# A change to a kernel

A Trainium2 kernel in raw Bass. Each change is traced through the code before it is run; then its result is given, and at the end why.

## The inputs

The reference program's inputs, by name, type and shape:

~~~text
L0_attn_x: float32 [4, 1024, 128]
L0_attn_ln_gamma: float32 [128]
L0_attn_ln_beta: float32 [128]
L0_attn_w_qkv: float32 [128, 384]
L0_attn_b_qkv: float32 [384]
L0_attn_w_out: float32 [128, 128]
L0_attn_b_out: float32 [128]
L0_ffn_W_fc: float32 [512, 128]
L0_ffn_W_proj: float32 [128, 512]
L1_attn_Wq: float32 [128, 128]
L1_attn_bq: float32 [128]
L1_attn_Wk: float32 [128, 128]
L1_attn_bk: float32 [128]
L1_attn_Wv: float32 [128, 128]
L1_attn_bv: float32 [128]
L1_attn_Wo: float32 [128, 128]
L1_attn_bo: float32 [128]
L1_ffn_cn_w1: float32 [128, 128]
L1_ffn_cn_b1: float32 [128]
L1_ffn_cn_w2: float32 [128, 64]
L1_ffn_cn_b2: float32 [64]
L1_ffn_cn_w3: float32 [64, 32]
L1_ffn_cn_b3: float32 [32]
L1_ffn_cn_w4: float32 [32, 1]
L1_ffn_cn_b4: float32 [1]
L1_ffn_gc_w1: float32 [128, 64]
L1_ffn_gc_b1: float32 [64]
L1_ffn_gc_w2: float32 [64, 32]
L1_ffn_gc_b2: float32 [32]
L1_ffn_gc_w3: float32 [32, 1]
L1_ffn_gc_b3: float32 [1]
L1_ffn_adaptive_range: float32 [1]
~~~

## The kernel

This version passes the check below. Parts that the changes do not touch are left out, as marked.

~~~python
from contextlib import ExitStack
import numpy as np
import concourse.bass as bass
from concourse import mybir
F32 = mybir.dt.float32
# ... lines 6 to 11 stand in the diff
P = 128
B, T, C = 4, 1024, 128
H, D = 16, 8
N = B * T
NT = N // P
BT = T // P
HALF = 512
HT = HALF // P
G = 4
# ... lines 21 to 41 left out
    "b3": [P, 1], "g1": [C, H1], "g2": [H1, H2], "g3": [H2, 1], "gb1": [H1, 1], "gb2": [H2, 1],
    "scalars": [P, 3],
}
# ... lines 45 to 67 stand in the diff
def after_first(eng, count, body):
    body(0)
# ... lines 70 to 81 left out
        ins = nc.tensor.matmul(out[c:c + COLUMN, :], weight[:, c:c + COLUMN], rows, start=start, stop=stop, tile_position=(0, c))
    return ins
class Chain:
    def __init__(self, eng, sem, base=0):
        self.eng, self.sem, self.base, self.n = eng, sem, base, 0
    def mark(self, ins):
        self.n += 1
        ins.then_inc(self.sem, 1)
    def wait(self):
        self.eng.wait_ge(self.sem, self.base + self.n)
    def after(self, ins):
        self.mark(ins)
        self.wait()
# ... lines 95 to 101 left out
RING = 4
CUT = HALF // 2
SLOTS = 3
PER = BT * NG * 2
W9 = D + 1
WX = 3 * W9
KN = 32
# ... lines 109 to 111 left out
def build(nc, a):
    x_t = a["L0_attn_x"].rearrange("b (t p) c -> p (b t) c", p=P)
    out_t = a["out"].rearrange("b (t p) c -> p (b t) c", p=P)
    with ExitStack() as ctx:
        def sb(name, shape, dt=F32):
            return ctx.enter_context(nc.sbuf_tensor(name, shape, dt))
# ... lines 118 to 137 left out
        for name in ("x_first", "x_second", "x_rest", "cn_zeroed", "cn_in", "zeroed", "made", "stored00", "stored01", "stored02",
                     "stored03", "stored10", "stored11", "wo_in", "w1_in", "ext_kept"):
            s[name] = ctx.enter_context(nc.semaphore(name))
        s["staged"] = [[ctx.enter_context(nc.semaphore(f"staged{n}{gp}")) for gp in range(2)] for n in range(2)]
        with ExitStack() as ctx0:
            def sb0(name, shape, dt=F32):
                return ctx0.enter_context(nc.sbuf_tensor(name, shape, dt))
# ... lines 145 to 212 left out
def v_columns(v_ps, vt, bv, hf, s2):
    def by_head(ap):
        return ap.rearrange("p t (g s j d) -> p (t g) s j d", g=2, s=2, j=G)[:, :, s2, :, :]
    at = 2 * W9 * s2
    return (vt[:, HT * hf:HT * hf + HT, :, :, at:at + D].rearrange("p t g j d -> p (t g) j d"),
            by_head(v_ps[:, :].rearrange("p (t c) -> p t c", c=C)), by_head(bv[:, :, :]))
def spread(pool, s, b):
    for s2 in range(2):
        by_head = s["xn"][:, BT * b:BT * b + BT, :].rearrange("p t (g s j d) -> p (t g) s j d", g=2, s=2, j=G)[:, :, s2, :, :]
        at = 2 * W9 * s2
        ins = pool.tensor_copy(s["vt"][b % 2][:, :, :, :, at:at + D].rearrange("p t g j d -> p (t g) j d"), by_head)
    return ins
def prologue(nc, a, s, x_t):
    M = 2 * B
    with ExitStack() as ctx:
        def sb(name, shape, dt=F32):
# ... lines 229 to 235 stand in the diff
        fc, proj = sb("fc", [P, FC, C]), sb("proj", [P, FF])
        ext_bf = [sb(f"ext_bf{side}", [3 * H, T], BF16) for side in range(2)]
# ... lines 238 to 244 left out
        parts, ext = s["early"] + s["parts"], s["ext"]
# ... lines 246 to 259 left out
        with nc.Block() as block:
            @block.sync
            def _(sp):
# ... lines 263 to 290 left out
                for m in range(M - 2):
# ... lines 292 to 297 left out
                    if m == 3:
                        sp.wait_ge(ext_rdy, 1)
                        sp.dma_start(s["q_ext"][1].rearrange("r (b t) -> r b t", b=B),
                                     ext[0][0:3 * H, :].rearrange("r (o t) -> r o t", o=1).broadcast_to([3 * H, B, T])).then_inc(s["ext_kept"], 16)
                        sp.wait_ge(ext_rdy, 2)
                        sp.dma_start(s["k_ext"], ext[1][0:3 * H, :]).then_inc(s["ext_kept"], 16)
            @block.gpsimd
            def _(pool):
                constants_on_pool(nc, pool, s)
                pool.memset(s["head_of"][:, :], 0.0).then_inc(headed, 1)
                pool.wait_ge(headed, 1)
                for d in range(D):
                    pool.affine_select(out=s["head_of"][:, 0:H], in_=s["head_of"][:, 0:H], compare_op=ALU.not_equal, fill=1.0,
                                       base=-d, pattern=[[-D, H]], channel_multiplier=1).then_inc(headed, 1)
                    pool.wait_ge(headed, d + 2)
                pool.memset(s["cn"]["w3"][:, :], 0.0).then_inc(s["cn_zeroed"], 1)
                for n in range(2):
                    for s2 in range(2):
                        at = 2 * W9 * s2 + D
                        ins = pool.memset(s["vt"][n][:, :, :, :, at:at + 1], 1.0)
                ins.then_inc(v_preset, 1)
                pool.wait_ge(ext_in, 32)
                for z in range(2):
                    pool.tensor_copy(ext[z][0:3 * H, :], ext_bf[z][:, :]).then_inc(ext_rdy, 1)
                pool.wait_ge(rooted, 1)
                for m in range(6, M):
                    for t in range(HT):
                        n = HT * m + t
                        ins = pool.tensor_scalar(hs[:, n, :], s["x"][:, n, :], s["mean"][:, n:n + 1], rstd[:, 0, n:n + 1],
                                                 ALU.subtract, ALU.mult)
                    ins.then_inc(hs_late, 1)
            @block.scalar
            def _(act):
# ... lines 331 to 374 left out
            def _(dve):
# ... lines 376 to 402 left out
                def low_of(m, z):
                    hf = m % 2
                    dve.wait_ge(squared, 2 * m + z + 1)
                    nc.vector.scalar_tensor_tensor(parts[m % 4][:, z, 1, :], pq[hf][z][:, :], b_col[:, z:z + 1],
                                                   parts[m % 4][:, z, 0, :].bitcast(F32), ALU.add, ALU.subtract).then_inc(lo_rdy, 1)
                def peak_of(b):
                    dve.wait_ge(norm_ps, 2 * b + 2)
                    nc.vector.reduce_max(norms[:, b:b + 1], pn[:, :], axis=AX.X).then_inc(norm_in, 1)
# ... lines 411 to 414 left out
                for k in range(ROOT_STEPS):
                    root(0, BT, k)
                    ch.wait()
# ... lines 418 to 430 left out
                for k in range(ROOT_STEPS):
                    root(BT, FIRST, k)
                    spread_of(FIRST + k, FIRST + k + 1)
                    ch.wait()
# ... lines 435 to 443 left out
                for k in range(ROOT_STEPS):
                    root(FIRST, NT, k)
                    if k == 2:
                        dve.wait_ge(bv_in, 16)
# ... lines 448 to 453 stand in the diff
                ratios()
                normalized(5)
                for m in range(2, M):
# ... lines 457 to 463 stand in the diff
                        dve.wait_ge(misc_ps, 4 + hf)
                        if hf == 0:
                            dve.wait_ge(v_zero, 1)
                            dve.wait_ge(v_preset, 1)
                        for s2 in range(2):
                            dst, src, add = v_columns(misc, s["vt"][0], s["bv0"], hf, s2)
                            ins = nc.vector.tensor_tensor(dst, src, add, ALU.add)
# ... lines 471 to 482 left out
            def _(pe):
# ... lines 484 to 493 left out
                def norms_of(m):
# ... lines 495 to 498 left out
                    for z in range(2):
                        at = 2 * KN * hf + KN * z
# ... lines 501 to 537 left out
                            n = HT * (m - 5) + t
                            ins = nc.tensor.matmul(misc[:, t * C:(t + 1) * C], s["y"][:, n, :], w0[:, 2, :], start=True, stop=True)
                        ins.then_inc(misc_ps, 1)
# ... lines 541 to 547 stand in the diff
        def sb(name, shape, dt=F32):
            return ctx.enter_context(nc.sbuf_tensor(f"m{layer}_{name}", shape, dt))
        sem = Semaphores(nc, s["ctx"], f"m{layer}_")
# ... lines 551 to 561 left out
        copied, scored, limited, reduced, base_in, split, turned, row_in, out, again, early = (sem(x) for x in (
            "copied", "scored", "limited", "reduced", "base_in", "split", "turned", "row_in", "out", "again", "early"))
        def unit(b, gp, gs, qt):
            return b * (NG * BT) + gs * BT + qt + 2 * BT * gp
        with nc.Block() as block:
            @block.sync
            def _(sp):
                with sp.If(sp.value_load(s["flag"][0:1, 0:1], min_val=0, max_val=1) > 0):
                    sp.dma_start(base[:, :, :], a["q_shift"][layer]).then_inc(base_in, 16)
                    if layer == 0:
                        keep_last(sp, s, [early, early])
                        sp.wait_ge(early, 64)
                    for n in range(2 * (2 - layer)):
                        sp.wait_ge(s[f"stored{layer}{n}"], 32 * B if layer else 32 * (2 - n // 2))
                    for gp in range(1 + layer):
                        sp.wait_ge(s["staged"][layer][gp], 16 * LOADS)
                    with sp.Fori(0, B) as b:
                        for gp in range(2):
                            sp.wait_ge(used[gp], START + b)
                            load_pair(sp, s, layer, b, gp, staged[gp])
                    sp.wait_ge(row_in, START + NT)
                    sp.dma_start(s["q_ext"][layer], rows[:, :]).then_inc(out, 16)
                    sp.wait_ge(out, 16)
                    for gp in range(2):
                        load_pair(sp, s, layer, 0, gp, again)
                    sp.wait_ge(again, 2 * 16 * LOADS)
                with sp.Else():
                    sp.nop()
            @block.tensor
            def _(pe):
                with pe.If(pe.value_load(s["flag"][0:1, 0:1], min_val=0, max_val=1) > 0):
                    with pe.Fori(0, B) as b:
                        for gp in range(2):
                            with pe.Fori(0, 2) as gs:
                                with pe.Fori(0, BT) as qt:
                                    pe.wait_ge(copied, unit(b, gp, gs, qt) + 1)
                                    for i in range(G):
                                        part = slice(STACK * i, STACK * i + STACK)
                                        for k0 in range(0, T, HALF):
                                            ins = nc.tensor.matmul(sc[i][:, k0:k0 + HALF], q_now[part, :], k_now[part, k0:k0 + HALF],
                                                                   start=True, stop=True)
                                    ins.then_inc(scored, 1)
                    with pe.Fori(0, NT) as t:
                        pe.wait_ge(split, 6)
                        pe.wait_ge(row_in, START + t)
                        nc.tensor.transpose(sc[0][:, 0:P // 2].bitcast(BF16),
                                            parts[:, bass.ds(t, 1), :, :].rearrange("p o r h -> p (o r h)"),
                                            s["ident_bf"][:, :]).then_inc(turned, 1)
                with pe.Else():
                    pe.nop()
            @block.vector
            def _(dve):
                with dve.If(dve.value_load(s["flag"][0:1, 0:1], min_val=0, max_val=1) > 0):
# ... lines 615 to 623 left out
                    with dve.Fori(0, B) as b:
                        for gp in range(2):
                            with dve.Fori(0, 2) as gs:
                                with dve.Fori(0, BT) as qt:
# ... lines 628 to 630 left out
                                    group = bass.ds(gs + 2 * gp, 1)
                                    nc.vector.tensor_copy(q_now[:, :], q_st[:, group, bass.ds(qt * P, P)].rearrange("p o t -> p (o t)"))
                                    nc.vector.tensor_copy(k_now[:, :], k_st[:, group, :].rearrange("p o t -> p (o t)")).then_inc(copied, 1)
                                    dve.wait_ge(scored, now + 1)
                                    for i in range(G):
                                        source = sc[i]
                                        if causal:
# ... lines 638 to 640 left out
                                            nc.vector.tensor_tensor(masked[:, :], sc[i][:, :], allowed[:, bass.ds(qt * -P + (T - P), T)],
                                                                    ALU.add).then_inc(limited, 1)
# ... lines 643 to 670 left out
    work.update(stats=sb("stats", [P, HT, 6]), moments=sb("moments", [P, HT, 2]))
    return work
def half_norm_op(nc, chain, s, work, first, k):
# ... lines 674 to 677 left out
    chain.wait()
# ... lines 679 to 682 left out
        ins = nc.vector.tensor_scalar_add(work["var"][:, :], moments[:, :, 1], EPS)
    else:
        ins = root_step(nc, k - HT - 2, *(work[x][:, :] for x in ("var", "fix", "root", "rstd")))
# ... lines 686 to 688 left out
        ins = nc.vector.tensor_scalar(s["xs1"][:, HT * hf + n, :], s["x"][:, first + n, :], work["moments"][:, n, 0:1],
                                      work["rstd"][:, n:n + 1], ALU.subtract, ALU.mult)
# ... lines 691 to 731 left out
def first_attention(nc, a, s):
    S = B * PER
    ENDS = 2 * 2
    STEP_END = PER // ENDS
# ... lines 736 to 738 left out
        return next(n for n, one in enumerate(fills) if one[0:3] == (kind, b, hf))
    def pieces_at(pair):
        return [(n, kind, b, hf, pairs.index(pair), len(pairs)) for n, (kind, b, hf, pairs) in enumerate(fills)
                if pair in pairs]
    def place(t):
        b, r = divmod(t, PER)
        gp, r = divmod(r, 2 * STEP_END)
        qh, r = divmod(r, STEP_END)
        gs, kt = divmod(r, BT)
        return b, gp, qh, gs, kt
# ... lines 749 to 755 stand in the diff
        hidden = [own[:, f, :] for f in range(FC)]
        on, xs1, norms = s["on"], s["xs1"], s["norms1"]
# ... lines 758 to 760 left out
        mem = [s["ext"][0][:, HALF * n:HALF * n + HALF].rearrange("p (t c) -> p t c", c=C) for n in range(2)]
        count = sb("count", [P, HT, C])
        th = [s["ext"][1][:, HALF * hf:HALF * hf + HALF].rearrange("p (t c) -> p t c", c=C) for hf in range(2)]
        square = [sb(f"square{hf}", [P, 2, HALF], BF16) for hf in range(2)]
        work = half_norm_tiles(sb)
        scores = [ctx.enter_context(nc.psum_tensor(f"a0_sc{n}", [P, 2, HALF], F32)) for n in range(SLOTS)]
        o_ps = ctx.enter_context(nc.psum_tensor("a0_o", [P, HALF], F32))
        side = ctx.enter_context(nc.psum_tensor("a0_side", [P, HALF], F32))
        side_tiles = side[:, :].rearrange("p (t c) -> p t c", c=C)
        staged = s["staged"][0]
        scored, expd, pv_done = sem("scored"), sem("expd"), sem("pv_done")
# ... lines 772 to 781 left out
        with nc.Block() as block:
            @block.sync
            def _(sp):
                def load(b, gp):
                    last = PER * (b - 1) + 2 * STEP_END * (gp + 1) - 1
                    sp.wait_ge(scored, 2 * last + 2)
# ... lines 788 to 797 left out
                for name, slots, wait in (("L0_attn_w_out", s["wo_x"], s["wo_in"]), ("L1_attn_Wo", s["wo_x1"], s["w1_in"])):
                    by_slot = a[name].rearrange("(u j d) c -> j u d c", u=4, j=G)
                    for j in range(G):
                        sp.dma_start(slots[32 * j:32 * j + 32, :], by_slot[j]).then_inc(wait, 16)
# ... lines 802 to 821 left out
            def _(act):
                for t in range(S):
                    b, gp, qh, gs, kt = place(t)
                    if t >= RING:
                        act.wait_ge(pv_done, t - RING + 1)
                    for pair in range(2):
                        unit = 2 * t + pair
                        act.wait_ge(scored, unit + 1)
                        nc.scalar.activation(probs[t % RING][:, 2 * pair:2 * pair + 2, :], scores[unit % SLOTS][:, :, :],
                                             ACT.Exp).then_inc(expd, 1)
                    for hf, at in ((0, 42), (1, 62)):
                        if t % PER == at:
                            act.wait_ge(spiked, SPIKE_OPS * (2 * b + hf + 1))
                            nc.scalar.activation(th[hf][:, :, :], s["y"][:, tiles(b, hf), :], ACT.Tanh,
                                                 scale=GATE_SCALE).then_inc(th_rdy, 1)
            @block.gpsimd
            def _(pool):
                def update(b, hf):
                    pool.wait_ge(side_in, fill_index("mix", b, hf) + 1)
                    pool.wait_ge(gated, 2 * b + hf + 1)
                    pool.tensor_tensor(mix[hf][:, :, :], mix[hf][:, :, :], s["y"][:, tiles(b, hf), :], ALU.mult).then_inc(scaled, 1)
                    pool.wait_ge(scaled, 2 * b + hf + 1)
                    x = s["x"][:, tiles(b, hf), :]
                    pool.tensor_tensor(x, x, mix[hf][:, :, :], ALU.add).then_inc(updated, 1)
                def skips(b):
                    for hf in range(2):
                        pool.wait_ge(xs0_rdy, 2 * b + hf + 1)
                        skip = s["xn"][:, tiles(b, hf), :]
                        pool.tensor_tensor(skip, skip, s["bo"][:, 0:1, :].broadcast_to([P, HT, C]), ALU.add).then_inc(skip_rdy, 1)
                def squares(b, hf):
                    for f in range(FC):
                        pool.wait_ge(side_in, fill_index("fc", b, (hf, f)) + 1)
                        pool.tensor_tensor(hidden[f], hidden[f], hidden[f], ALU.mult).then_inc(hid_rdy, 1)
                def norm_squares(b, hf):
                    for z in range(2):
                        pool.wait_ge(side_in, fill_index("qk"[z], b, hf) + 1)
                        if b > 0:
                            pool.wait_ge(side_in, fill_index("norm", b - 1, hf) + 1)
                        high = parts[hf][:, z, 0, :].bitcast(F32)
                        pool.tensor_tensor(square[hf][:, z, :], high, high, ALU.mult).then_inc(sq_rdy, 1)
                for b in range(B):
                    if b > 0:
                        update(b - 1, 1)
                        skips(b)
                    squares(b, 0)
                    if b == 0:
                        pool.wait_ge(scaled_w, 1)
                        skips(b)
                    squares(b, 1)
                    if b > 0:
                        norm_squares(b - 1, 0)
                    update(b, 0)
                    if b > 0:
                        norm_squares(b - 1, 1)
            @block.vector
            def _(dve):
                ends, spike, norm1 = Chain(dve, end_link), Chain(dve, spiked), Chain(dve, ln1)
                def end(e):
                    t = turn[e % 2]
                    gp, hf = divmod(e % ENDS, 2)
                    dve.wait_ge(pv_done, STEP_END * e + STEP_END)
                    if e == 0:
                        dve.wait_ge(s["stored01"], 64)
                    nc.vector.transpose(t[:, :], o_ps[:, :]).then_inc(o_free, 1)
                    dve.wait_ge(o_free, e + 1)
                    gather(nc, ends, t[:, :], recip[:, :, :], s["gathered"][hf][:, :, :, :, :], gp)
                    if gp == 1:
                        ends.wait()
# ... lines 890 to 913 left out
                def extra(b, r):
# ... lines 915 to 939 left out
                    for hf, at, own in ((1, 6, b - 1), (0, 29, b)):
                        if 0 <= own < B and not (own == B - 1 and hf == 1):
                            first = BT * own + HT * hf
# ... lines 943 to 947 left out
                            if r == at + 2:
                                norm1.wait()
                                normed_half(nc, s, work, first, hf).then_inc(xs1_rdy, 1)
                def evacuate(n, kind, b, hf):
# ... lines 952 to 956 left out
                    elif kind == "y":
                        for t in range(HT):
                            at = BT * b + HT * hf + t
                            ins = nc.vector.tensor_scalar(s["y"][:, at, :], side_tiles[:, t, :], s["rho"][:, at:at + 1], None, ALU.mult)
                    elif kind == "v0":
                        if b >= 2:
                            dve.wait_ge(pv_done, PER * (b - 1))
                        for s2 in range(2):
                            dst, src, add = v_columns(side, vt[b % 2], s["bv0"], hf, s2)
# ... lines 966 to 993 left out
                nc.vector.memset(o_ps[:, :], 0.0).then_inc(o_clear, 1)
# ... lines 995 to 1002 left out
            def _(pe):
                pe.wait_ge(o_clear, 1)
                def score(t):
                    b, gp, qh, gs, kt = place(t)
# ... lines 1007 to 1009 left out
                    for unit in (2 * t, 2 * t + 1):
                        if unit >= SLOTS:
                            pe.wait_ge(expd, unit - SLOTS + 1)
                    for i in range(G):
# ... lines 1014 to 1016 left out
                        if i % 2 == 1:
                            ins.then_inc(scored, 1)
                def product(t, c0, c1):
                    b, gp, qh, gs, kt = place(t)
                    opens, closes = gs == 0 and kt == 0, gs == 1 and kt == BT - 1
                    if c0 == 0:
                        pe.wait_ge(expd, 2 * t + 2)
# ... lines 1024 to 1030 left out
                    if c1 == HALF:
                        ins.then_inc(pv_done, 1)
# ... lines 1033 to 1066 left out
                for pair in range(LAST):
                    if 2 * pair < S:
                        score(2 * pair)
                    if 0 <= 2 * pair - 1 - LAG < S:
# ... lines 1071 to 1073 left out
                    if 2 * pair < S:
                        score(2 * pair + 1)
# ... lines 1076 to 1082 stand in the diff
        return a[name].rearrange("(c o) -> c o", o=1)
    loads = [(cn["g1"][:, :], a["L1_ffn_gc_w1"]), (cn["g2"][:, :], a["L1_ffn_gc_w2"]),
# ... lines 1085 to 1087 left out
    for n, name in enumerate(("L1_ffn_cn_b4", "L1_ffn_gc_b3", "L1_ffn_adaptive_range")):
        loads.append((cn["scalars"][:, n:n + 1], column(name).broadcast_to([P, 1])))
# ... lines 1090 to 1104 left out
SIDE_DVE = ("mix31", "q30", "k30", "v30", "n30", "q31", "k31", "v31", "n31")
def middle(nc, a, s):
# ... lines 1107 to 1113 stand in the diff
        w1, w2, w3, w4, b1, b2, b3, g1, g2, g3, gb1, gb2, scalars = (s["cn"][name] for name in (
            "w1", "w2", "w3", "w4", "b1", "b2", "b3", "g1", "g2", "g3", "gb1", "gb2", "scalars"))
# ... lines 1116 to 1164 left out
        with nc.Block() as block:
            @block.sync
            def _(sp):
                for e in range(3, 6):
                    own = slice(WAYS * e + EXTRA, P, STACK)
                    sp.dma_start(s["k_st"][own, :, :].bitcast(F32),
                                 s["k_ext"][H * (e - 3):H * (e - 2), :].rearrange("(g j) t -> j g t", g=NG)).then_inc(ext_in, 16)
                    sp.dma_start(s["q_st"][own, :, :].bitcast(F32), s["one_ext"].rearrange("(g j) t -> j g t", g=NG)).then_inc(ext_in, 16)
                for hf in range(2):
                    sp.wait_ge(stored[hf], 32 * (B - 1))
                for gp in range(2):
                    load_pair(sp, s, 1, 0, gp, s["staged"][1][gp])
                for hf in range(2):
                    for z in range(2):
                        sp.wait_ge(side_dve, dve_count(f"{'qk'[z]}3{hf}"))
                        rows = (s["q_hl"][1], s["k_hl"][1])[z]
                        tok = slice(T * OWN + HALF * hf, T * OWN + HALF * hf + HALF)
                        sp.dma_start(rows[:, :, tok], parts[hf][:, z, :, :].bitcast(F32)).then_inc(stored[hf], 16)
                sp.wait_ge(ext_in, 16 * 6)
            @block.gpsimd
            def _(pool):
                def squares(hf):
                    for z in range(2):
                        pool.wait_ge(side_act, act_count(f"{'qk'[z]}3{hf}"))
                        high = parts[hf][:, z, 0, :].bitcast(F32)
                        pool.tensor_tensor(square[hf][:, z, :], high, high, ALU.mult).then_inc(sq_rdy, 1)
                squares(0)
                pool.wait_ge(side_act, act_count("xt31"))
                pool.tensor_copy(xt31, half(OWN, 1)).then_inc(saved, 1)
                for b in range(2):
                    spread(pool, s, b)
                squares(1)
            @block.scalar
            def _(act):
# ... lines 1199 to 1274 left out
            def _(dve):
# ... lines 1276 to 1365 left out
            def _(pe):
# ... lines 1367 to 1387 left out
                def last_layer(n):
# ... lines 1389 to 1394 left out
                    for q in range(4):
                        rows = slice(H2 * q, H2 * q + H2)
                        ins = nc.tensor.matmul(ps[z][:, q, :], w4_all[rows, :], h3[rows, :], start=True, stop=True,
                                               tile_position=(H2 * q, 0))
# ... lines 1399 to 1478 left out
                last_layer(ROUNDS - 1)
                norms_of(1, pa[:, 3, :])
# ... lines 1481 to 1490 stand in the diff
        for qh in range(2):
            own = HT * qh
            def whole(gs):
                return [([(gs, kt, 0, 0, HALF)], ()) for kt in range(own)]
            def diagonal(gs):
                return [([(gs, own, 0, 0, HALF)], (0,)),
                        ([(gs, own + 1, P, 0, 3 * P), (gs, own + 3, 3 * P, 3 * P, P)], (0, 3))]
            shared = [([(gs, own + 2, 2 * P, 2 * P * gs, 2 * P) for gs in range(2)], (0, 2))]
# ... lines 1499 to 1514 left out
def second_attention(nc, a, s, out_t):
    plan = causal_steps()
    PER1 = len(plan)
    S = B * PER1
# ... lines 1519 to 1524 left out
    def fill_index(kind, b, hf):
        return next(n for n, one in enumerate(fills) if one[0:3] == (kind, b, hf))
    def pieces_at(pair):
        return [(n, kind, b, hf, pairs.index(pair), len(pairs)) for n, (kind, b, hf, pairs) in enumerate(fills)
                if pair in pairs]
    def masked_count(t):
        b, r = divmod(t, PER1)
        return b * sum(len(step[3]) > 0 for step in plan) + sum(len(step[3]) > 0 for step in plan[:r + 1])
# ... lines 1533 to 1545 stand in the diff
        side_tiles = side[:, :].rearrange("p (t c) -> p t c", c=C)
        tail_banks = [scores[t // 2][:, t % 2, 0:C] for t in range(HT)]
        staged = s["staged"][1]
        scored, expd, pv_done, masked = sem("scored"), sem("expd"), sem("pv_done"), sem("masked")
# ... lines 1550 to 1555 stand in the diff
        def tiles(b, hf):
            return slice(BT * b + HT * hf, BT * b + HT * hf + HT)
# ... lines 1558 to 1563 stand in the diff
                def load(b, gp):
                    last = PER1 * (b - 1) + PER1 // 2 * (gp + 1) - 1
                    sp.wait_ge(scored, 2 * last + 2)
                    load_pair(sp, s, 1, b, gp, staged[gp])
                def keep(b, hf):
                    sp.wait_ge(updated, 2 * b + hf + 1)
                    sp.dma_start(out_t[:, tiles(b, hf), :], s["x"][:, tiles(b, hf), :]).then_inc(kept[hf], 16)
                for hf in range(2):
                    sp.wait_ge(s[f"stored1{hf}"], 32 * B)
                for b in range(B):
                    if b + 1 < B:
                        load(b + 1, 0)
                    if b > 0:
                        keep(b - 1, 1)
                    if b + 1 < B:
                        load(b + 1, 1)
                    keep(b, 0)
                for k in range(2):
                    sp.wait_ge(tailed[k], 1)
                    sp.dma_start(out_t[:, tail_tiles(k), :], s["x"][:, tail_tiles(k), :]).then_inc(kept[k], 16)
                sp.wait_ge(kept[0], 16 * (B + 1))
                sp.wait_ge(kept[1], 16 * B)
            @block.scalar
            def _(act):
                for t in range(S):
                    b, r = divmod(t, PER1)
                    if t >= RING:
                        act.wait_ge(pv_done, t - RING + 1)
# ... lines 1592 to 1599 stand in the diff
                            if b > 0:
                                act.wait_ge(gated, 2 * (b - 1) + hf + 1)
                            nc.scalar.activation(th[hf][:, :, :], s["y"][:, tiles(b, hf), :], ACT.Tanh, scale=0.5).then_inc(th_rdy, 1)
            @block.gpsimd
            def _(pool):
                def update(b, hf):
                    pool.wait_ge(side_in, fill_index("mix", b, hf) + 1)
                    pool.wait_ge(gated, 2 * b + hf + 1)
                    pool.tensor_tensor(mix[hf][:, :, :], mix[hf][:, :, :], s["y"][:, tiles(b, hf), :], ALU.mult).then_inc(scaled, 1)
                    pool.wait_ge(scaled, 2 * b + hf + 1)
                    x = s["x"][:, tiles(b, hf), :]
                    pool.tensor_tensor(x, x, mix[hf][:, :, :], ALU.add).then_inc(updated, 1)
                def mask(t):
                    columns = plan[t % PER1][3]
                    if not columns:
                        return
                    pool.wait_ge(expd, 2 * t + 2)
# ... lines 1617 to 1621 left out
                for t in range(S):
# ... lines 1623 to 1626 left out
                    if 0 < b < B - 1 and r == 5:
                        pool.wait_ge(pv_done, PER1 * b)
                        spread(pool, s, b + 1).then_inc(v_rdy, 1)
                    if b == B - 1 and r == 24:
                        pool.wait_ge(gated, 2 * B)
                        pool.tensor_tensor(mix[1][:, :, :], s["y"][:, tiles(b, 1), :], s["bo"][:, 1:2, :].broadcast_to([P, HT, C]),
                                           ALU.mult).then_inc(lifted, 1)
                        pool.wait_ge(lifted, 1)
                        x = s["x"][:, tiles(b, 1), :]
                        pool.tensor_tensor(x, x, mix[1][:, :, :], ALU.add).then_inc(lifted, 1)
# ... lines 1637 to 1640 left out
                pool.tensor_tensor(x, x, mix[1][:, 0:2, :], ALU.add).then_inc(tailed[0], 1)
            @block.vector
            def _(dve):
                ends = Chain(dve, end_link)
                def lift(e):
                    b, k = divmod(e, ENDS)
                    dve.wait_ge(pv_done, PER1 * b + closing[k] + 1)
                    nc.vector.transpose(turn[e % 2][:, :], o_ps[:, :]).then_inc(o_free, 1)
                def settle(e):
# ... lines 1650 to 1653 left out
                    if gp == 1:
                        ends.wait()
                        nc.vector.transpose(on[hf][:, :], s["gathered"][hf][:, :, :, :, :].rearrange("p n g s d -> p (n g s d)")).then_inc(on_rdy, 1)
                def gate(b, hf):
                    y = s["y"][:, tiles(b, hf), :]
                    dve.wait_ge(th_rdy, 2 * b + hf + 1)
                    nc.vector.scalar_tensor_tensor(y, th[hf][:, :, :], 1.0, y, ALU.add, ALU.mult).then_inc(gated, 1)
                def evacuate(n, kind, b, hf):
# ... lines 1662 to 1664 left out
                    elif kind == "mix":
                        if b > 0:
                            dve.wait_ge(updated, 2 * (b - 1) + hf + 1)
                        nc.vector.tensor_tensor(mix[hf][:, :, :], side_tiles, s["bo"][:, 1:2, :].broadcast_to([P, HT, C]),
                                                ALU.add).then_inc(side_in, 1)
                def settle_last(k):
# ... lines 1671 to 1673 left out
                    last = s["gathered"][1][:, blocks, :, :, :]
                    ends.after(nc.vector.transpose(t, o_ps[:, cols]))
                    gather(nc, ends, t, recip[:, blocks, :], last, 1)
                    ends.wait()
                    nc.vector.transpose(on[1][:, cols], last.rearrange("p n g s d -> p (n g s d)")).then_inc(tail_on, 1)
                def gain(k):
                    dve.wait_ge(tail_ps, k + 1)
                    if k == 0:
# ... lines 1682 to 1687 stand in the diff
                    b, r = divmod(pair, PER1 // 2)
# ... lines 1689 to 1694 stand in the diff
                    if ending:
                        settle(e)
                        e += 1
# ... lines 1698 to 1703 stand in the diff
                gain(0)
                gain(1)
                dve.wait_ge(gained, 2)
                x = s["x"][:, tail_tiles(1), :]
                nc.vector.tensor_tensor(x, x, mix[1][:, 2:4, :], ALU.add).then_inc(tailed[1], 1)
            @block.tensor
            def _(pe):
                pe.wait_ge(o_clear, 1)
                def score(t):
                    b, r = divmod(t, PER1)
                    gp, qh, pieces, columns, opens, _ = plan[r]
                    steep = gp == 0 and len(columns) > 0 and pieces[0][0] == 0
# ... lines 1716 to 1724 stand in the diff
                            capped = i < STEEP and steep and gs == 0
                            ins = nc.tensor.matmul(banks[i][:, at:at + w], k_st[part, 2 * gp + gs, kt * P:(kt + 1) * P],
                                                   q_st[part, 2 * gp + gs, qh * HALF + q0:qh * HALF + q0 + w], start=True, stop=not capped)
                            if i % 2 == 1 and n == len(pieces) - 1 and not (steep and gs == 0):
                                ins.then_inc(scored, 1)
                        if steep and gs == 0:
                            for i in range(STEEP):
                                ins = nc.tensor.matmul(banks[i][:, columns[n] * P:columns[n] * P + CORNER], s["ident_bf"][:, :],
                                                       s["mask_kq"][:, 0:CORNER], start=False, stop=True)
                            if n == len(pieces) - 1:
                                ins.then_inc(scored, 2)
                def shares(t):
                    _, _, pieces, _, opens, _ = plan[t % PER1]
# ... lines 1738 to 1743 left out
                    gs, kt, _, _, _ = pieces[0]
                    return [(gs, kt, 0, 0, CUT)], [(gs, kt, CUT, CUT, HALF - CUT)]
                def product(t, share):
                    b, r = divmod(t, PER1)
                    gp, qh, _, columns, opens, closes = plan[r]
                    pieces = shares(t)[share]
                    first, last = share == 0 or not shares(t)[0], share == 1 or not shares(t)[1]
                    if not pieces:
                        return
                    if first:
                        if columns:
                            pe.wait_ge(masked, masked_count(t))
                        else:
                            pe.wait_ge(expd, 2 * t + 2)
                        if opens and t > 0:
                            pe.wait_ge(o_free, ENDS * b + closing.index(next(c for c in closing if c >= r)))
                        if b > 1 and r == 0:
# ... lines 1761 to 1771 stand in the diff
                    if kind == "z":
                        for t in range(HT):
# ... lines 1774 to 1780 left out
                for pair in range(LAST):
                    if 2 * pair < S:
                        score(2 * pair)
                    if 0 <= 2 * pair - 1 - LAG1 < S:
# ... lines 1785 to 1787 left out
                    if 2 * pair < S:
                        score(2 * pair + 1)
# ... lines 1790 to 1801 stand in the diff
        "L1_ffn_cn_b2", "L1_ffn_cn_w3", "L1_ffn_cn_b3", "L1_ffn_cn_w4", "L1_ffn_cn_b4", "L1_ffn_gc_w1", "L1_ffn_gc_b1",
        "L1_ffn_gc_w2", "L1_ffn_gc_b2", "L1_ffn_gc_w3", "L1_ffn_gc_b3", "L1_ffn_adaptive_range"]
def position_rows():
    slopes = 2.0 ** (-8.0 * (np.arange(H) + 1) / H)
    shift = (slopes.astype(np.float32)[:, None] * (T - 1 - np.arange(T, dtype=np.float32))).astype(np.float32)
    q = np.zeros((2, ROWS - SPLIT_ROWS, H, T), np.uint16)
    k = np.zeros((2, ROWS - SPLIT_ROWS, H, T), np.uint16)
# ... lines 1809 to 1830 left out
~~~

## The check

Each version is built for the chip and then run in the instruction-level simulator with its race detector on. The run must end, and the outputs must be finite and agree with the reference within bounds. A version can fail by a data race, a semaphore race, a deadlock, NaN or inf, wrong values, a read of memory that it has not written, or a refusal by the build. The simulator fills memory that was never written with NaN and refuses most reads of bytes that still belong to an earlier tile.

## Change 1, to the kernel above

~~~diff
--- before.py
+++ after.py
@@ -6,6 +6,7 @@
 F32R = mybir.dt.float32r
 BF16 = mybir.dt.bfloat16
 I32 = mybir.dt.int32
+U32 = mybir.dt.uint32
 ALU = mybir.AluOpType
 ACT = mybir.ActivationFunctionType
 AX = mybir.AxisListType
@@ -45,23 +46,13 @@
 COUPLING_LOADS = 23
 class Semaphores:
     def __init__(self, nc, ctx, prefix):
-        self.nc, self.ctx, self.prefix, self.all = nc, ctx, prefix, []
+        self.nc, self.ctx, self.prefix = nc, ctx, prefix
     def __call__(self, name):
-        self.all.append(self.ctx.enter_context(self.nc.semaphore(f"{self.prefix}{name}")))
-        return self.all[-1]
+        return self.ctx.enter_context(self.nc.semaphore(f"{self.prefix}{name}"))
     def pair(self, name):
         return self.many(name, 2)
     def many(self, name, n):
         return [self(f"{name}{k}") for k in range(n)]
-    def wiped(self):
-        ids = sorted(h.num for h in self.all)
-        firsts = [n for n in ids if n - 1 not in ids]
-        with self.nc.Block() as block:
-            @block.sync
-            def _(sp):
-                for n in firsts:
-                    end = next(m for m in range(n, n + len(ids) + 1) if m not in ids)
-                    sp.sem_clear(range(n, end))
 def reached(eng, sem, count):
     if not (isinstance(count, int) and count <= 0):
         eng.wait_ge(sem, count)
@@ -229,7 +220,7 @@
             return ctx.enter_context(nc.sbuf_tensor(f"p_{name}", shape, dt))
         def ps(name):
             return ctx.enter_context(nc.psum_tensor(f"p_{name}", [P, HALF], F32))
-        sem = Semaphores(nc, ctx, "p_")
+        sem = Semaphores(nc, s["ctx"], "p_")
         w_raw = sb("w_raw", [P, 3, C])
         norm_col = sb("norm_col", [P, 2])
         beta = sb("beta", [P, P])
@@ -448,6 +439,8 @@
                         nc.vector.tensor_tensor(s["bv0"][:, :, :], s["bv0"][:, :, :],
                                                 misc[:, C:2 * C].rearrange("p (o c) -> p o c", o=1).broadcast_to([P, HT, C]),
                                                 ALU.add).then_inc(misc_in, 1)
+                    if k == 0:
+                        peak_of(0)
                     if k in (5, 8):
                         low_of(2, k // 8)
                     ch.wait()
@@ -457,7 +450,7 @@
                     if m > 2:
                         low_of(m, 0)
                         low_of(m, 1)
-                    if m % 2 == 0:
+                    if m % 2 == 0 and m > 2:
                         peak_of(m // 2 - 1)
                     if m in (5, 6):
                         hf = m - 5
@@ -541,7 +534,6 @@
                 norms_of(M - 1)
                 pe.wait_ge(tail, 1)
                 nc.tensor.matmul(tr[0][0:1, 0:P], top[:, :], s["ident"][:, :], start=True, stop=True).then_inc(peak_turned, 1)
-        sem.wiped()
 def row_maxima(nc, a, s, layer):
     causal = layer == 1
     with ExitStack() as ctx:
@@ -749,7 +741,7 @@
     with ExitStack() as ctx:
         def sb(name, shape, dt=F32):
             return ctx.enter_context(nc.sbuf_tensor(f"a0_{name}", shape, dt))
-        sem = Semaphores(nc, ctx, "a0_")
+        sem = Semaphores(nc, s["ctx"], "a0_")
         q_st, k_st, vt, parts = s["q_st"], s["k_st"], s["vt"], s["parts"]
         probs = [sb(f"probs{n}", [P, G, HALF]) for n in range(RING)]
         own, late = (t[:, :, :, :].bitcast(F32).rearrange("p z n t -> p (z n) t") for t in s["early"])
@@ -1076,7 +1068,6 @@
                     if 0 <= 2 * pair - LAG < S:
                         product(2 * pair - LAG, 0, HALF)
                         product(2 * pair + 1 - LAG, 0, CUT)
-        sem.wiped()
 def load_coupling_weights(sp, a, s):
     cn = s["cn"]
     def column(name):
@@ -1107,7 +1098,7 @@
     with ExitStack() as ctx:
         def sb(name, shape, dt=F32):
             return ctx.enter_context(nc.sbuf_tensor(f"n_{name}", shape, dt))
-        sem = Semaphores(nc, ctx, "n_")
+        sem = Semaphores(nc, s["ctx"], "n_")
         ROUNDS = STREAMS * CYCLES
         OWN = B - 1
         Q = P // 4
@@ -1481,10 +1472,21 @@
                 pe.wait_ge(peaks, 1)
                 nc.tensor.matmul(pa[0:1, 3, 0:2 * KN], top[:, :], s["ident"][0:2 * KN, 0:2 * KN], start=True,
                                  stop=True).then_inc(peak_turned, 1)
-        sem.wiped()
 LAG1 = 2
 CORNER = 96
 STEEP = 1
+GROUP_STEPS = 18
+TAKEN = HALF // 2
+TAKES = {6: 0, 7: 1, 8: 2, 9: 3, 12: 1, 14: 3}
+POWER_SETS = ((0, 4), (4, 6))
+POWER_AT = ((5, 5, 5, 6, 6, 7), (8, 8, 8, 8, 9, 9))
+HELD_OUT = (8, 9)
+FRACTION, EXPONENT, ONE = 0x007FFFFF, 0x7F800000, 0x3F800000
+BITS_PER_E = float(np.float32(2.0 ** 23 / np.log(2.0)))
+BITS_OF_ONE = float(np.float32((127.0 - 6.2072499967381) * 2.0 ** 23))
+LEADING = 2.0 ** (BITS_OF_ONE / 2.0 ** 23 - 127.0)
+QUARTIC = [float(np.float32(c / LEADING)) for c in (-0.0021252070, 0.16661338, 0.31201603, 0.50996422)]
+POWER_OPS = 6
 def causal_steps():
     steps = []
     for gp in range(2):
@@ -1533,13 +1535,15 @@
     with ExitStack() as ctx:
         def sb(name, shape, dt=F32):
             return ctx.enter_context(nc.sbuf_tensor(f"a1_{name}", shape, dt))
-        sem = Semaphores(nc, ctx, "a1_")
+        sem = Semaphores(nc, s["ctx"], "a1_")
         q_st, k_st, vt, on = s["q_st"], s["k_st"], s["vt"], s["on"]
         probs = [sb(f"probs{n}", [P, G, HALF]) for n in range(RING)]
         turn = [sb(f"turn{n}", [P, HALF]) for n in range(2)]
         recip = sb("recip", [P, HALF // 32, 2])
         mix = [sb(f"mix{hf}", [P, HT, C]) for hf in range(2)]
         th = [sb(f"th{hf}", [P, HT, C]) for hf in range(2)]
+        held, bits = (t[:, :, :, :].bitcast(F32).rearrange("p z n t -> p (z n t)") for t in s["early"])
+        fraction = s["ext"][0]
         scores = [ctx.enter_context(nc.psum_tensor(f"a1_sc{n}", [P, 2, HALF], F32)) for n in range(SLOTS)]
         o_ps = ctx.enter_context(nc.psum_tensor("a1_o", [P, HALF], F32))
         side = ctx.enter_context(nc.psum_tensor("a1_side", [P, HALF], F32))
@@ -1550,6 +1554,7 @@
         o_clear, o_free, end_link, on_rdy = sem("o_clear"), sem("o_free"), sem("end_link"), sem("on_rdy")
         side_ps, side_in, th_rdy, gated = sem("side_ps"), sem("side_in"), sem("th_rdy"), sem("gated")
         v_rdy, scaled, updated, lifted = (sem(x) for x in ("v_rdy", "scaled", "updated", "lifted"))
+        taken, powered = sem("taken"), sem("powered")
         tail_on, tail_ps, gained = (sem(x) for x in ("tail_on", "tail_ps", "gained"))
         tailed = sem.pair("tailed")
         kept = sem.many("kept", 2)
@@ -1558,6 +1563,15 @@
         def tail_tiles(k):
             first = BT * (B - 1) + HT + 2 * k
             return slice(first, first + 2)
+        def taken_columns(h):
+            return slice(0, TAKEN) if h % 2 == 0 else slice(HALF - TAKEN, HALF)
+        def kept_columns(t, h):
+            if TAKES.get(t % GROUP_STEPS) != h:
+                return 0, HALF
+            return (TAKEN, HALF) if h % 2 == 0 else (0, HALF - TAKEN)
+        def taken_count(t):
+            g, r = divmod(t, GROUP_STEPS)
+            return g * len(TAKES) + sum(at <= r for at in TAKES)
         with nc.Block() as block:
             @block.sync
             def _(sp):
@@ -1592,8 +1606,10 @@
                     for pair in range(2):
                         unit = 2 * t + pair
                         act.wait_ge(scored, unit + 1)
-                        nc.scalar.activation(probs[t % RING][:, 2 * pair:2 * pair + 2, :],
-                                             scores[unit % SLOTS][:, :, :], ACT.Exp).then_inc(expd, 1)
+                        columns = slice(kept_columns(t, 2 * pair)[0], HALF + kept_columns(t, 2 * pair + 1)[1])
+                        nc.scalar.activation(probs[t % RING][:, 2 * pair:2 * pair + 2, :].rearrange("p n t -> p (n t)")[:, columns],
+                                             scores[unit % SLOTS][:, :, :].rearrange("p n t -> p (n t)")[:, columns],
+                                             ACT.Exp).then_inc(expd, 1)
                     for hf in range(2):
                         if r == TANH_AT[hf]:
                             act.wait_ge(side_in, fill_index("z", b, hf) + 1)
@@ -1682,6 +1698,33 @@
                         dve.wait_ge(lifted, 2)
                     banks = scores[k][:, :, 0:C]
                     nc.vector.tensor_tensor(mix[1][:, 2 * k:2 * k + 2, :], banks, s["y"][:, tail_tiles(k), :], ALU.mult).then_inc(gained, 1)
+                power = Chain(dve, powered)
+                def take(t):
+                    h = TAKES.get(t % GROUP_STEPS)
+                    if h is None or t >= S:
+                        return
+                    unit = 2 * t + h // 2
+                    at = TAKEN * list(TAKES).index(t % GROUP_STEPS)
+                    dve.wait_ge(scored, unit + 1)
+                    nc.vector.tensor_scalar(bits[:, at:at + TAKEN].bitcast(U32), scores[unit % SLOTS][:, h % 2, taken_columns(h)],
+                                            BITS_PER_E, BITS_OF_ONE, ALU.mult, ALU.add).then_inc(taken, 1)
+                def power_op(g, j, k):
+                    first, last = (TAKEN * n for n in POWER_SETS[j])
+                    y, out, m = bits[:, first:last], held[:, first:last], fraction[:, 0:last - first]
+                    if k == 0:
+                        dve.wait_ge(taken, len(TAKES) * g + POWER_SETS[j][1])
+                        if g > 0:
+                            dve.wait_ge(pv_done, GROUP_STEPS * g)
+                        ins = nc.vector.tensor_scalar(m.bitcast(U32), y.bitcast(U32), FRACTION, ONE, ALU.bitwise_and, ALU.bitwise_or)
+                    elif k == 1:
+                        ins = nc.vector.tensor_scalar(y.bitcast(U32), y.bitcast(U32), EXPONENT, None, ALU.bitwise_and)
+                    elif k < POWER_OPS - 1:
+                        power.wait()
+                        ins = nc.vector.scalar_tensor_tensor(out, m if k == 2 else out, QUARTIC[k - 2], m, ALU.add, ALU.mult)
+                    else:
+                        power.wait()
+                        ins = nc.vector.scalar_tensor_tensor(out, out, QUARTIC[k - 2], y, ALU.add, ALU.mult)
+                    power.mark(ins)
                 nc.vector.memset(o_ps[:, :], 0.0).then_inc(o_clear, 1)
                 e = 0
                 for pair in range(LAST):
@@ -1689,6 +1732,7 @@
                     ending = e < B * ENDS - 1 and 2 * pair - LAG1 > PER1 * (e // ENDS) + closing[e % ENDS]
                     if ending:
                         lift(e)
+                    take(2 * pair)
                     for n, kind, at, hf, piece, pieces in pieces_at(pair):
                         if piece == pieces - 1:
                             evacuate(n, kind, at, hf)
@@ -1698,6 +1742,14 @@
                     for hf in range(2):
                         if b < B and r == GATE_AT[hf]:
                             gate(b, hf)
+                    take(2 * pair + 1)
+                    group, place = divmod(pair, GROUP_STEPS // 2)
+                    for j in range(2):
+                        for k in range(POWER_OPS):
+                            if POWER_AT[j][k] == place and group < 2 * B:
+                                power_op(group, j, k)
+                            elif POWER_AT[j][k] == place + GROUP_STEPS // 2 and group > 0:
+                                power_op(group - 1, j, k)
                 dve.wait_ge(pv_done, S)
                 settle_last(0)
                 settle_last(1)
@@ -1716,9 +1768,12 @@
                     banks = [scores[(2 * t + i // 2) % SLOTS][:, i % 2, :] for i in range(G)]
                     if opens and qh == 0:
                         pe.wait_ge(staged[gp], 16 * LOADS * (b + 1))
-                    for unit in (2 * t, 2 * t + 1):
-                        if unit >= SLOTS:
-                            pe.wait_ge(expd, unit - SLOTS + 1)
+                    for unit in (2 * t - SLOTS, 2 * t + 1 - SLOTS):
+                        if unit >= 0:
+                            pe.wait_ge(expd, unit + 1)
+                            h = TAKES.get(unit // 2 % GROUP_STEPS)
+                            if h is not None and h // 2 == unit % 2:
+                                pe.wait_ge(taken, taken_count(unit // 2))
                     for n, (gs, kt, q0, at, w) in enumerate(pieces):
                         for i in range(G):
                             part = slice(STACK * i, STACK * i + STACK)
@@ -1761,11 +1816,24 @@
                             pe.wait_ge(v_rdy, b - 1)
                     for n, (gs, kt, q0, at, w) in enumerate(pieces):
                         for h in range(G):
-                            ins = nc.tensor.matmul(o_ps[32 * h:32 * h + 2 * W9, q0:q0 + w],
-                                                   vt[b % 2][:, kt, gp, h, W9 * gs:W9 * gs + 2 * W9], probs[t % RING][:, h, at:at + w],
+                            begin, end = kept_columns(t, h)
+                            begin, end = max(begin, at), min(end, at + w)
+                            if begin >= end:
+                                continue
+                            ins = nc.tensor.matmul(o_ps[32 * h:32 * h + 2 * W9, q0 - at + begin:q0 - at + end],
+                                                   vt[b % 2][:, kt, gp, h, W9 * gs:W9 * gs + 2 * W9], probs[t % RING][:, h, begin:end],
                                                    start=opens, stop=closes and last and n == len(pieces) - 1, tile_position=(0, 32 * h))
                     if last:
                         ins.then_inc(pv_done, 1)
+                def held_product(g, j):
+                    b, gp = divmod(g, 2)
+                    pe.wait_ge(powered, POWER_OPS * (2 * g + j + 1))
+                    for n in range(*POWER_SETS[j]):
+                        r = list(TAKES)[n]
+                        h, (gs, kt, _, _, _) = TAKES[r], plan[GROUP_STEPS * gp + r][2][0]
+                        nc.tensor.matmul(o_ps[32 * h:32 * h + 2 * W9, taken_columns(h)],
+                                         vt[b % 2][:, kt, gp, h, W9 * gs:W9 * gs + 2 * W9], held[:, TAKEN * n:TAKEN * n + TAKEN],
+                                         start=False, stop=False, tile_position=(0, 32 * h))
                 def piece_of(n, kind, b, hf, piece, pieces):
                     if piece == 0:
                         pe.wait_ge(side_in, n)
@@ -1790,12 +1858,15 @@
                     if 0 <= 2 * pair - LAG1 < S:
                         product(2 * pair - LAG1, 0)
                         product(2 * pair + 1 - LAG1, 0)
+                    for j in range(2):
+                        group, place = divmod(pair - HELD_OUT[j], GROUP_STEPS // 2)
+                        if place == 0 and 0 <= group < 2 * B:
+                            held_product(group, j)
                 for k in range(2):
                     pe.wait_ge(tail_on, k + 1)
                     for t in (2 * k, 2 * k + 1):
                         ins = nc.tensor.matmul(tail_banks[t], on[1][:, t * P:(t + 1) * P], s["wo_x1"][:, :], start=True, stop=True)
                     ins.then_inc(tail_ps, 1)
-        sem.wiped()
 _INS = ["L0_attn_x", "L0_attn_ln_gamma", "L0_attn_ln_beta", "L0_attn_w_qkv", "L0_attn_b_qkv", "L0_attn_w_out",
         "L0_attn_b_out", "L0_ffn_W_fc", "L0_ffn_W_proj", "L1_attn_Wq", "L1_attn_bq", "L1_attn_Wk", "L1_attn_bk",
         "L1_attn_Wv", "L1_attn_bv", "L1_attn_Wo", "L1_attn_bo", "L1_ffn_cn_w1", "L1_ffn_cn_b1", "L1_ffn_cn_w2",
~~~

### Trace

1. Hunks in order.
 - Alias `U32`.
 - `Semaphores` loses `all` and `wiped`. Prologue, `first_attention`, `middle` and `second_attention` now take semaphores from `s["ctx"]`, and four `sem.wiped()` calls go.
 - Prologue DVE: `peak_of(0)` moves from m = 2 to k = 0 of the third root loop. It touches `pn`, `norms`, `norm_ps`, `norm_in`.
 - Constants `TAKES`, `POWER_SETS`, `POWER_AT`, `HELD_OUT`, `QUARTIC` and others.
 - `second_attention`: `held`, `bits` over `s["early"]`, `fraction` over `s["ext"][0]`, and semaphores `taken`, `powered`.
 - ACT: Exp over part of a two-bank score slot.
 - DVE: `take` and `power_op`.
 - PE: `score` also waits on `taken`, `product` skips taken columns, `held_product` is new.

2. Semaphores. `wiped` cleared numbers so that a later phase could reuse them. With `s["ctx"]`, as `row_maxima` already does, no number is reused, so each starts unshared. The removed block only cleared, and each phase still ends with its own `nc.Block()`. The Trainium skill gives 256 semaphores per core. Several semaphore lists are left out, so the total cannot be formed.

3. `peak_of(0)` at k = 0 waits `norm_ps` >= 2, which PE raises in `norms_of(0)` and `norms_of(1)`. Could PE be waiting for later DVE work? At k = 2 DVE raises `misc_in`, and at k = 5 `low_of(2, 0)` waits `squared` >= 5, so work for m = 2 needs none of the DVE work after the loop. PE's order around `norms_of` is left out, so the part between k = 0 and k = 5 stays open. The order of `norm_in` is unchanged: b = 0 before b = 1.

4. Plan size. For qh = 0, own = 0: no wholes, 4 diagonals, 1 shared, giving 5. For qh = 1: 8 + 4 + 1 = 13. The sum is 18 = `GROUP_STEPS`, so PER1 = 36, S = 144, with 8 groups = 2B. All `TAKES` (6, 7, 8, 9, 12, 14) lie in qh = 1, steps 5 to 17, after the opening step 5. `held_product` assumes a piece with q0 = at = 0 and width 512, which wholes and first diagonals have. A first diagonal masks only column block 0, and odd heads take 256..511. The exact order is left out; heads 1 and 3 at steps 9, 12 and 14 suit either type.

5. Storage. `bits` and `held` need 6 * 256 = 1536 fp32 columns. The first attention views an `early` tile as FC tiles in `own[:, f, :]`; the exact shape is left out. `fraction` needs at most 4 * 256 = 1024 columns, and `ext` is sliced up to 1024 over all partitions in `mem`. Each is written before it is read: `take` fills `bits`, k = 0 fills `m`, k = 2 fills `out`.

6. Exp slices. At t = 6, h = 0, pair 0 reads columns 256..1023. At t = 7, h = 1, it reads 0..767. At t = 14, h = 3, pair 1 reads 0..767. So `probs` lacks exactly the taken half. In `product`, t = 7 share 1 has at = 256, h = 1: begin 256, end 256, `continue`. At t = 9, h = 3 is skipped in share 1, so `ins` is the h = 2 matmul and carries `pv_done`; matmuls complete in program order by the Trainium skill's TensorE page. No unwritten column is read.

7. Score slot reuse. `score(t)` reuses units 2t-3 and 2t-2. For unit 12 (t = 6, h = 0), `score(7)` waits `taken` >= `taken_count(6)` = 1. For unit 29 (t = 14, h = 3), `score(16)` waits for 6. For group 7, step 14: 42 + 6 = 48. PE therefore overwrites only after both readers.

8. Does `take` collide with Exp? Both wait `scored` >= unit + 1 and nothing orders them. At t = 6, DVE reads columns 0..255 of a bank while ACT reads 256..511 of the same bank. The bytes are disjoint and both are reads, so no value can change under a byte-wise race test. The Trainium skill's PSUM page says ScalarE and VectorE reads of one bank and quadrant collide on silicon, even at disjoint columns. The check is the simulator's detector; whether it counts two reads is not printed. This is a real exposure.

9. `power_op` chain. For each group, j = 0 runs at places 5,5,5,6,6,7 and j = 1 at 8,8,8,8,9,9, with place 9 meaning the next group's place 0. Order is j0 k0..5, then j1 k0..5, so the total 6 * (2g + j + 1) matches `held_product`. k = 0 waits `taken` >= 6g+4 or 6g+6. k = 1 rewrites `y` in place right after k = 0 has read it, with no wait. The Trainium skill's Vector page says the next operation normally starts only when the pipe empties; its warning concerns read after write. From k = 2 each operation waits for all earlier marks.

10. Reuse. `m` for j = 1: j0's k = 5 waited for k = 4, its last reader. `held` in group g > 0: k = 0 waits `pv_done` >= 18g, raised on PE after both held products of g-1. `bits` columns 1024..1535 of the next group are taken at places 6 and 7, after place 5's k = 2 waited for j1's k = 5. Closed.

11. Does PE against DVE lock? First take: PE pair 3 issues `score(6)`, DVE pair 3 takes it before any evacuation, then `score(7)` proceeds. `take(7)` ends DVE pair 3 and is needed at PE pair 4. Middle: `take(12)` opens DVE pair 6 and `score(13)` is PE pair 6. `held_product(0, 0)` at PE pair 8 needs k = 5 of DVE pair 7. `held_product(0, 1)` at PE pair 9 needs DVE pair 9; the lift for closing 17 needs 2 * pair - 2 > 17, pair 10, so it comes later. Last: group 7 finishes at pair 72 through `group > 0`, `power_op(7, 1, ...)`, and product 143's second share is pair 73, so the loops must reach it anyway. `GATE_AT` and `TANH_AT` are left out; the gate's wait could matter only if its step ran ahead of its pair.

12. Accumulation. Held products at pairs 8 and 9 follow opening step 5 and precede the closing share of step 17 at pair 10. They use `start=False`, and columns 0..511 were set by the opening step, which is not taken. `pv_done` for step 17 comes after them, so `lift` sees the full sum.

13. Arithmetic. `bits` = 2^23 * (s / ln 2 + 120.793). At m = 1 the polynomial gives 0.01353 - 0.00213 + 0.16661 + 0.31202 + 0.50996 = 1.000; at m = 2 it gives 0.2165 - 0.0170 + 0.6665 + 0.6240 + 0.5100 = 2.000. The four operations give ((((m+q0)m+q1)m+q2)m+q3)y, and division by `LEADING` restores the 6.207 shift. A score below about -83.7 makes the number negative; stored as `U32` it must clamp to zero, and then `y` = 0 gives 0. The Trainium skill does not say how the conversion treats negatives. A wrapped value would be wrong, but the choice of an unsigned type fits clamping.

14. Legality. `take` reads one PSUM input and writes 4-byte SBUF. The bitwise operations act on 32-bit data with raw immediates. The two-tensor operations start both inputs at partition 0. `held` is fp32 like `probs`.

15. Weighing. No certain fault follows from the printed lines. The riskiest new access is `take` reading a bank beside Exp: it is read against read on disjoint columns, and `pe.wait_ge(taken, ...)` guards the only later write. Behind it come the negative conversion, the left-out waits and the semaphore total. The forecast is a pass, with a bank conflict as the main alternative.

Verdict before the run: it passes the check (chance of passing: 68 in 100).

### Result

The version failed with a data race.

~~~text
PsumBankConflict: PSUM bank conflict (core 0): Activation READ(a1_sc0) and the earlier DVE READ(a1_sc0) both use PSUM bank 0, partitions 0-31, and nothing orders them: the earlier instruction is DVE instruction #777 and engine Activation is only synchronized with DVE instructions through #776.
Prior Instruction I-10403 : DVE TensorScalarPtr wait:S[a1_scored]>=13 out=[dt.uint32@early1_set:[[2048, 128], [1, 256]]] in=[dt.float32@a1_sc0_set:[[1024, 128], [1, 256]], 12102203, 1013283008] op0=AluOpType.mult reverse0=False op1=AluOpType.add reverse1=False apply_transpose=False is_tensor_scalar_addr=False is_scalar_tensor_tensor=False is_tensor_tensor_scan=False negate_second_output=False  update:S[a1_taken]++1
Current Instruction I-9432 : ACT Activation wait:S[a1_scored]>=13 out=[dt.float32@a1_probs2_set+256:[[2048, 128], [1, 768]]] in=[dt.float32@a1_sc0_set+256:[[1024, 128], [1, 768]], 0, 1, 0] func=ActivationFunctionType.Exp  update:S[a1_expd]++1
~~~

## Trying a fix

Step 8 found it: both reads wait only `a1_scored` >= 13, so DVE #777, `take(6)` on `a1_sc0`, and the `Exp` of unit 12 are unordered in bank 0. `Exp` must wait on `taken`; the reverse wait would also tie DVE to `probs` reuse.

~~~diff
--- before.py
+++ after.py
@@ -1607,4 +1607,7 @@
                         unit = 2 * t + pair
                         act.wait_ge(scored, unit + 1)
+                        h = TAKES.get(t % GROUP_STEPS)
+                        if h is not None and h // 2 == pair:
+                            act.wait_ge(taken, taken_count(t))
                         columns = slice(kept_columns(t, 2 * pair)[0], HALF + kept_columns(t, 2 * pair + 1)[1])
                         nc.scalar.activation(probs[t % RING][:, 2 * pair:2 * pair + 2, :].rearrange("p n t -> p (n t)")[:, columns],
~~~

For all six entries of `TAKES`, `Exp` now follows the DVE read of its slot; unit 12 waits for count 1. Counts rise in DVE order, so later increments are harmless. The new risk is a deadlock if `gate` precedes `take(7)` or `take(9)` while its `Tanh` sits behind that `Exp`; `GATE_AT` and `TANH_AT` are left out. Negative conversion, and a later fault hidden by this one, also remain possible. A pass is more likely. Chance of passing: 80 in 100.

The patched version passed the check.

The run confirms that the new wait cures the reported conflict, and that the deadlock feared around `gate` does not occur; a chip run was not made. The wait orders only the `Exp` units whose slots `take` reads. It gives up their overlap with that DVE read and leaves the split of the columns intact. PE's own wait on `taken` is now redundant, since the `expd` count it waits for follows `taken`. No further place shows the slip.

## Why change 1 failed

The Trainium skill's PSUM page has the deciding rule: two engines may not use one bank and 32-partition quadrant at once, even if both only read and their columns are disjoint. Before the change only ACT read the scores in these slots, between `scored` from PE and PE's wait on `expd`; DVE's `gain` reads two slots only in the tail, after `tail_ps`. The change makes DVE's `take` a second reader of a score bank, and both readers wait only for the same count of `scored`.

The results on a chip could be wrong: that page measured a ScalarE read with a VectorE read raising `PSUM_COLLISION` on 20 of 20 executes when the streams overlap, with wrong data mostly returned. This kernel on a chip is not run.

The trace in hindsight. Step 8 had its facts right and did not draw their consequence. It cited the rule on reads of one bank, yet weighed against it that "no value can change under a byte-wise race test" and left open whether the detector counts two reads. That byte-wise test was assumed, and the page states that colliding readers mostly get wrong data, so the cited rule pointed to a failure.

Step 15 drew the wrong forecast from this. It offered `pe.wait_ge(taken, ...)` as the guard, but that wait orders only PE's later write after the reads and does nothing between ACT and DVE. Its "No certain fault follows from the printed lines" was the false conclusion: what step 8 called "a real exposure" is the fault.

Steps 6 and 7 hold: the column arithmetic and the wait counts on `taken` are unchanged in the patched version, which passes. So are step 13's constants and its conversion to `U32`.

To carry over. When a change lets a second engine access a PSUM bank, require an ordering between the two engines wherever they touch the same 32-partition quadrant of it, or give them separate banks or quadrants. This holds even if both only read and their columns are disjoint.
